# A change to a kernel

A Trainium2 kernel in raw Bass. Each change is traced through the code before it is run; then its result is given, and at the end why.

## The inputs

From the reference program:

~~~python
kernel_name = 'mk_metaformer_d1_conv_nhwc384_r4_dcdbd2'
~~~

The reference program's inputs, by name, type and shape:

~~~text
x: float32 [16, 56, 56, 96]
L0_conv_A: float32 [96, 96]
L0_conv_Bm: float32 [96, 96]
L0_conv_Cm: float32 [96, 96]
L0_conv_ln1_w: float32 [96]
L0_conv_ln1_b: float32 [96]
L0_conv_ln2_w: float32 [96]
L0_conv_ln2_b: float32 [96]
L0_conv_W1: float32 [96, 384]
L0_conv_b1: float32 [384]
L0_conv_W2: float32 [384, 96]
L0_conv_b2: float32 [96]
L0_ffn_gate_w: float32 [96, 4]
L0_ffn_gate_b: float32 [4]
L0_ffn_w1: float32 [4, 96, 384]
L0_ffn_b1: float32 [4, 384]
L0_ffn_w2: float32 [4, 384, 96]
L0_ffn_b2: float32 [4, 96]
~~~

## The kernel

This version passes the check below. Parts that the changes do not touch are left out, as marked.

~~~python
from contextlib import ExitStack
import concourse.bass as bass
from concourse import mybir
F32 = mybir.dt.float32
F32R = mybir.dt.float32r
I32 = mybir.dt.int32
U32 = mybir.dt.uint32
ALU = mybir.AluOpType
ACT = mybir.ActivationFunctionType
AX_X = mybir.AxisListType.X
P = 128
WIN = 7
TILES = WIN * WIN
SUBS = 8
C = 96
TOK = SUBS * P
BANK = 512
HALF_SUBS = SUBS // 2
HID = 384
KB = HID // P
EXPERTS = 4
N = TILES * TOK
EPS_C, EPS_1, EPS_T = 1e-6, 1e-5, 1e-5
COL_B, COL_W1, COL_E = 0, C, C + HID
WCOLS = COL_E + EXPERTS * HID
KR = C + 2
CG = C + EXPERTS
CGX = CG + EXPERTS
COL_X2, COL_BELOW, COL_T, COL_ID = 0, C, C + EXPERTS, 2 * C + EXPERTS
ROW = COL_ID + 1
PAIRS = ((0, 1), (0, 2), (0, 3), (1, 2), (1, 3), (2, 3))
TYPES = len(PAIRS)
BLK = BANK
BSUBS = BLK // P
BLOCKS = N // BLK + TYPES - 1
STRIDE = N + BLK
SPARE = TYPES * STRIDE
SPARE_BLOCKS = TYPES - 1
NOWHERE = float(1 << 20)
E_HI, E_LO, E_DHI, E_DLO, E_B2 = 0, HID, 2 * HID, 2 * HID + KB * C, 2 * HID + 2 * KB * C
# ... lines 41 to 46 stand in the diff
UNITS = 2 * KB
PART_RING = 5
UP_RING = 4
AHEAD = 3
IN_RING = 4
EW_RING = 4
# ... lines 53 to 55 left out
LN_R, LN_X, LN_T = 0, 1, 2
# ... lines 57 to 62 left out
def tile(t):
    return 0 <= t < TILES
def periods():
    return range(-3, TILES + 2)
class Region:
    def __init__(self):
        self.freed = None
    def take(self, pe, sem, value):
# ... lines 71 to 77 stand in the diff
    def ps(name, shape):
        return ctx.enter_context(nc.psum_tensor(name, shape, F32))
# ... lines 80 to 85 stand in the diff
        turn_ps = ps("turn_ps", [P, TOK])
        mix_ps = ps("mix_ps", [P, TOK])
        up_ps = ps("up_ps", [P, 2, BANK])
        y_ps = ps("y_ps", [P, BANK])
        tok_ps = ps("tok_ps", [P, BANK])
        mix_tok = mix_ps[:, :].rearrange("p (b n) -> p b n", b=2)[:, :, 0:HALF_SUBS * CGX].rearrange(
            "p b (s c) -> p b s c", s=HALF_SUBS)
# ... lines 93 to 98 stand in the diff
        w_lo = sb("w_lo", [P, WCOLS - COL_W1], F32R)
        a_aug = sb("a_aug", [C, CG])
        c_aug = sb("c_aug", [CG, CGX])
        gate_raw = sb("gate_raw", [C, EXPERTS])
        gate_bias = sb("gate_bias", [P, EXPERTS])
        d_mlp = sb("d_mlp", [P, KB, CG])
        d_raw = sb("d_raw", [P, KB * EXPERTS, C])
        d_hi = sb("d_hi", [P, KB * EXPERTS, C], F32R)
        d_lo = sb("d_lo", [P, KB * EXPERTS, C], F32R)
        b2_col = sb("b2_col", [P, 1 + EXPERTS])
# ... lines 109 to 114 stand in the diff
        ids0 = sb("ids0", [P, SUBS])
        restart = sb("restart", [P, TYPES, SUBS])
        tau7 = sb("tau7", [P, TYPES + 1])
        steps512 = sb("steps512", [P, TYPES, N // BLK])
        part_no = sb("part_no", [P, 1])
        expert_cols = sb("expert_cols", [P, EXPERTS])
# ... lines 121 to 127 stand in the diff
        x_xr = sb("x_xr", [P, 2, SUBS, CG])
        y_hi = sb("y_hi", [KR, TOK], F32R)
        y_lo = sb("y_lo", [C, TOK], F32R)
        g = sb("g", [P, G_RING, BANK])
        y_sb = sb("y_sb", [CG, 2, BANK])
        rows = sb("rows", [P, ROW_RING, SUBS, ROW])
        stats = sb("stats", [P, 3, SUBS, 6])
        moment = sb("moment", [P, 3, SUBS, 2])
        var_eps = sb("var_eps", [P, 3, SUBS])
# ... lines 137 to 144 stand in the diff
        beaten = sb("beaten", [P, SUBS, EXPERTS, EXPERTS])
        rank = sb("rank", [P, SUBS, EXPERTS])
# ... lines 147 to 152 stand in the diff
        place_sum = sb("place_sum", [P, SUBS])
        pos = sb("pos", [P, ROW_RING, SUBS], U32)
        found = sb("found", [P, TYPES])
        over = sb("over", [P, TYPES, N // BLK])
        n_blk = sb("n_blk", [P, TYPES + 1])
        last_blk = sb("last_blk", [P, TYPES + 1])
        first_blk = sb("first_blk", [P, TYPES + 1])
        nth = sb("nth", [P, TYPES + 1])
        mine = sb("mine", [P, TYPES + 1])
        picked = sb("picked", [P, 3, TYPES + 1])
# ... lines 163 to 167 left out
        pad_at = sb("pad_at", [1, TYPES], I32)
# ... lines 169 to 180 left out
        idx = sb("idx", [P, OUT_RING, BSUBS], U32)
        out_sb = sb("out_sb", [P, OUT_RING, BSUBS, C])
        b_row = rows[0:1, :, :, :].rearrange("p a s c -> p (a s c)")[:, 0:WCOLS]
# ... lines 184 to 203 stand in the diff
        base_set, score_counted = sem("base_set"), sem("score_counted")
        var_ok = [sem(f"var_ok{k}") for k in range(3)]
        rstd_r_ok, rstd_xt_ok = sem("rstd_r_ok"), sem("rstd_xt_ok")
        id_ok = sem("id_ok")
        scattered = [sem(f"scattered{i}") for i in range(ROW_RING)]
        table_step, table_turned, table_ok, pairs_spread, pair_ok = (
            sem(n) for n in ("table_step", "table_turned", "table_ok", "pairs_spread", "pair_ok"))
        spare_set, padded = sem("spare_set"), sem("padded")
        ew_loaded = [sem(f"ew_loaded{i}") for i in range(EW_RING)]
        dw_loaded = [sem(f"dw_loaded{i}") for i in range(EW_RING)]
        rows_loaded = [sem(f"rows_loaded{i}") for i in range(IN_RING)]
        t_turned, t_hi_ok, t_lo_ok = sem("t_turned"), sem("t_hi_ok"), sem("t_lo_ok")
        up2_done, gelu2_done, hi_done, lo_done, down2_done = (
            sem(n) for n in ("up2_done", "gelu2_done", "hi_done", "lo_done", "down2_done"))
        y2_copied, y2_turned, ex_ok, weight_step, weight_ok, combined, idx_ok = (
            sem(n) for n in ("y2_copied", "y2_turned", "ex_ok", "weight_step", "weight_ok", "combined", "idx_ok"))
        stored = [sem(f"stored{i}") for i in range(OUT_RING)]
# ... lines 221 to 227 left out
        def up_bank(n):
            return (turn_ps[:, half(0)], turn_ps[:, half(1)], up_ps[:, 0, :], up_ps[:, 1, :])[n % UP_RING]
        def y2_bank(q):
            return mix_ps[0:C, half(q % 2)]
        @block.sync
        def _(sp):
            def load_x(t):
                if t >= X_RING:
# ... lines 236 to 243 stand in the diff
                sp.dma_start(sorted_rows[at:at + BLK, :].rearrange("(p s) c -> p (s c)", s=BSUBS),
                             pad_rows[:, :, :].rearrange("p s c -> p (s c)")).then_inc(spare_set, 16)
            sp.wait_ge(later_prep, 2)
            sp.wait_ge(act_prep, 2)
            sp.wait_ge(bias_rows, 48)
            for e in range(EXPERTS):
                r, c, d = slice(e * P, (e + 1) * P), slice(HID * (1 + e), HID * (2 + e)), slice(KB * e, KB * (e + 1))
                for at, src in ((E_HI, f(w_hi[:, c])), (E_LO, f(w_lo[:, c])),
                                (E_DHI, f(d_hi[:, d, :]).rearrange("p k c -> p (k c)")),
# ... lines 253 to 260 stand in the diff
                sp.dma_start(sorted_rows[bass.ds(at, BLK), :].rearrange("(p s) c -> p (s c)", s=BSUBS),
                             pad_rows[:, :, :].rearrange("p s c -> p (s c)")).then_inc(padded, 16)
            sp.wait_ge(expert_saved, 16 * 5 * EXPERTS)
            sp.wait_ge(spare_set, 16 * SPARE_BLOCKS)
            sp.wait_ge(padded, 16 * TYPES)
            for i in range(ROW_RING):
                sp.wait_ge(scattered[i], 16 * SUBS * len(range(i, TILES, ROW_RING)))
            def load_rows(b):
                if b >= IN_RING:
                    sp.wait_ge(combined, 2 * (b - IN_RING) + 2)
                at = sp.value_load(table[0:1, b:b + 1], min_val=0, max_val=SPARE + (SPARE_BLOCKS - 1) * BLK)
                sp.dma_start(rows2[:, b % IN_RING, :, :].rearrange("p s c -> p (s c)"),
                             sorted_rows[bass.ds(at, BLK), :].rearrange("(p s) c -> p (s c)", s=BSUBS)).then_inc(
                                 rows_loaded[b % IN_RING], 16)
            def expert_at(q):
                b, i = q // 2, q % 2
                return sp.value_load(table[0:1, (1 + i) * P + b:(1 + i) * P + b + 1], min_val=0, max_val=(EXPERTS - 1) * P)
            def load_up(q):
                if q >= EW_RING:
                    sp.wait_ge(up2_done, KB * (q - EW_RING + 1))
                at = expert_at(q)
                sp.dma_start(f(ew[:, q % EW_RING, 0:E_DHI]), expert_w[bass.ds(at, P), 0:E_DHI]).then_inc(ew_loaded[q % EW_RING], 16)
            def load_down(q):
                if q >= EW_RING:
                    sp.wait_ge(y2_copied, q - EW_RING + 1)
                at = expert_at(q)
                sp.dma_start(f(ew[:, q % EW_RING, E_DHI:EW]), expert_w[bass.ds(at, P), E_DHI:EW]).then_inc(
# ... lines 288 to 301 left out
        def _(pool):
# ... lines 303 to 326 left out
            pool.memset(pad_rows[:, :, COL_ID:ROW], NOWHERE).then_inc(const_step, 1)
            for k, (a, b) in enumerate(PAIRS):
                pool.memset(vec[:, 1, k:k + 1], float(P * a))
                ins = pool.memset(vec[:, 2, k:k + 1], float(P * b))
            ins.then_inc(const_step, 1)
            pool.memset(vec[:, 2, TYPES:TYPES + 1], float(P)).then_inc(const_step, 1)
            pool.tensor_scalar(tau7[:, :], tau7[:, :], float(STRIDE), 0.0, ALU.mult, ALU.add).then_inc(const_step, 1)
            pool.wait_ge(const_step, 20)
            pool.tensor_scalar(base[:, :], tau7[:, 0:TYPES], 1.0, -1.0, ALU.mult, ALU.add).then_inc(const_step, 1)
# ... lines 336 to 341 left out
            def rstd_of_x_and_t(t):
                if tile(t):
                    pool.wait_ge(var_ok[LN_X], t + 1)
# ... lines 345 to 351 stand in the diff
            def scatter(t, subs):
                r = t % ROW_RING
                if subs[0] == 0:
                    pool.wait_ge(pos_step, POS_STEPS * (t + 1))
                    pool.wait_ge(t_n_ok, t + 1)
                    pool.tensor_scalar(rows[:, r, :, COL_ID], ids0[:, :], 1.0, float(t * TOK), ALU.mult, ALU.add).then_inc(id_ok, 1)
                    pool.wait_ge(id_ok, t + 1)
                for s in subs:
                    pool.indirect_dma_start(
                        out=sorted_rows[:, :], out_offset=bass.IndirectOffsetOnAxis(ap=pos[:, r, s:s + 1], axis=0),
                        in_=rows[:, r, s, :], in_offset=None).then_inc(scattered[r], 16)
# ... lines 363 to 369 left out
            def powers(b):
# ... lines 371 to 373 left out
                pool.tensor_tensor(ex[:, b % 2, :, :], euler[:, :].rearrange("p (s e) -> p s e", s=BSUBS),
                                   rows2[:, b % IN_RING, :, COL_BELOW:COL_T], ALU.pow).then_inc(ex_ok, 1)
# ... lines 376 to 389 left out
        def _(act):
            act.dma_start(w_raw[:, COL_B:COL_W1], up_w[:, COL_B:COL_W1]).then_inc(first_loaded, 16)
            act.dma_start(ln_col[:, :], ln_wb[:, :]).then_inc(first_loaded, 16)
            act.dma_start(w_raw[:, COL_W1:COL_E], up_w[:, COL_W1:COL_E]).then_inc(first_loaded, 16)
            act.dma_start(b_row[:, COL_W1:], up_b[:, :]).then_inc(first_loaded, 16)
            act.dma_start(gate_raw[:, :], gate_w[:, :]).then_inc(first_loaded, 16)
            act.dma_start(turned[:, :], turned_w[:, :]).then_inc(first_loaded, 16)
            act.wait_ge(ones_set, 1)
            act.dma_start(a_aug[:, 0:C], state_w[:, 0:C]).then_inc(first_loaded, 16)
            act.dma_start(c_aug[0:C, 0:C], state_w[:, C:]).then_inc(first_loaded, 16)
            act.dma_start(b2_col[0:C, :], down_b[:, :]).then_inc(mlp_loaded, 16)
            act.dma_start(d_mlp[:, :, 0:C], mlp_down_w.rearrange("(s p) c -> p s c", p=P)).then_inc(mlp_loaded, 16)
            act.dma_start(gate_bias[:, :], gate_b[:, :]).then_inc(mlp_loaded, 16)
            act.dma_start(w_raw[:, COL_E:], up_w[:, COL_E:]).then_inc(later_loaded, 16)
            act.dma_start(d_raw[:, :, :], down_w.rearrange("(s p) c -> p s c", p=P)).then_inc(later_loaded, 16)
            def biases():
                act.wait_ge(prep, PREP_STEPS)
                act.dma_start(b_aug[C:C + 1, 0:C], b_row[:, COL_B:COL_W1]).then_inc(bias_rows, 16)
                act.dma_start(f(w_hi[C:C + 1, :]), f(b_hi)).then_inc(bias_rows, 16)
                act.dma_start(f(w_hi[C + 1:KR, :]), f(b_lo)).then_inc(bias_rows, 16)
            def expert_parts():
# ... lines 411 to 426 stand in the diff
                    act.wait_ge(xr_turned, t)
                for s in range(SUBS):
                    ins = act.activation(xr_n[:, s, :], mix_tok[:, s // HALF_SUBS, s % HALF_SUBS, 0:C], ACT.Identity,
                                         scale=rstd_r[:, t % 2, s:s + 1], bias=shift_r[:, s:s + 1])
# ... lines 431 to 439 stand in the diff
                act.wait_ge(up_done, n + 1)
                if n >= G_RING:
                    act.wait_ge(down_done, n - G_RING + 1)
                act.activation(g[:, n % G_RING, :], up_ps[:, n % 2, :], ACT.Gelu).then_inc(gelu_done, 1)
            def copy_y(t, h):
# ... lines 445 to 448 left out
                if m == 0:
                    act.wait_ge(gate_sums, GATE_SUMS)
                act.activation(y_sb[:, m % 2, :], y_ps[0:CG, :], ACT.Identity, bias=b2_col[0:CG, 0:1]).then_inc(y_copied, 1)
            for p in periods():
                r = p + 1
                if tile(p):
                    act.wait_ge(xr_turned, p + 1)
# ... lines 456 to 463 stand in the diff
                        act.wait_ge(xr_summed, r)
                    act.copy(h_t[:, :], mix_ps[0:CG, :]).then_inc(h_t_ok, 1)
# ... lines 466 to 473 stand in the diff
                    gelu(p, 2)
                    gelu(p, 3)
                    copy_y(p, 0)
                    gelu(p, 4)
                if tile(r):
# ... lines 479 to 489 stand in the diff
                if tile(p):
                    copy_y(p, 1)
# ... lines 492 to 496 left out
            def part_hi(n):
# ... lines 498 to 500 left out
                act.copy(g_hi[:, n % PART_RING, :], g[:, n % G_RING, :]).then_inc(hi_done, 1)
            def t_hi(b):
# ... lines 503 to 505 left out
                act.copy(y_hi[0:C, half(b % 2)], y_ps[0:C, :]).then_inc(t_hi_ok, 1)
            def copy_y2(q):
# ... lines 508 to 510 left out
                act.activation(y_sb[0:C, q % 2, :], y2_bank(q), ACT.Identity,
                               bias=f(ew[0:C, q % EW_RING, E_B2:E_B2 + 1])).then_inc(y2_copied, 1)
# ... lines 513 to 528 left out
        def _(dve):
            dve.memset(a_aug[:, C:CG], 0.0)
            dve.memset(c_aug[:, :], 0.0)
            dve.memset(b2_col[C:P, :], 0.0).then_inc(ones_set, 1)
            dve.memset(b_aug[C:C + 1, :], 0.0).then_inc(ones_set, 1)
            dve.memset(var_eps[:, :, :], 1.0).then_inc(ones_set, 1)
            dve.memset(f(w_hi[C:P, :]), 0.0).then_inc(ones_set, 1)
            dve.memset(f(w_lo[C:P, :]), 0.0).then_inc(ones_set, 1)
            dve.memset(x_t[C:C + 1, :], 1.0).then_inc(ones_set, 1)
# ... lines 538 to 544 stand in the diff
                dve.tensor_tensor(b_row[:, COL_W1:COL_E], turn_ps[0:1, BANK:BANK + HID], b_row[:, COL_W1:COL_E],
                                  ALU.add).then_inc(prep, 1)
                dve.wait_ge(prep, 4)
                dve.tensor_copy(b_hi, b_row[:, COL_W1:]).then_inc(prep, 1)
                dve.tensor_copy(w_hi[0:C, 0:HID], w_sc[:, COL_W1:]).then_inc(prep, 1)
                dve.wait_ge(prep, 6)
                dve.tensor_tensor(b_lo, b_row[:, COL_W1:], f(b_hi), ALU.subtract).then_inc(prep, 1)
                dve.tensor_tensor(w_lo[0:C, 0:HID], w_sc[:, COL_W1:], f(w_hi[0:C, 0:HID]), ALU.subtract).then_inc(prep, 1)
                dve.wait_ge(ones_set, 7)
                dve.wait_ge(const_step, CONSTS)
# ... lines 555 to 560 stand in the diff
                dve.wait_ge(mlp_loaded, 16 * MLP_LOADS)
                dve.tensor_copy(c_aug[C:CG, CG:CGX], ident[C:CG, C:CG])
                dve.tensor_copy(c_aug[0:C, C:CG], mix_ps[0:C, BANK:BANK + EXPERTS])
                dve.tensor_copy(b2_col[C:CG, 0:1], mix_ps[C:CG, BANK + (1 + KB) * EXPERTS:BANK + (1 + KB) * EXPERTS + 1])
                dve.tensor_copy(d_mlp[:, :, C:CG], mix_ps[:, BANK + EXPERTS:BANK + (1 + KB) * EXPERTS].rearrange(
                    "p (k e) -> p k e", k=KB)).then_inc(gate_sums, 1)
            def later_weights():
                dve.wait_ge(act_prep, 2)
                dve.tensor_tensor(w_lo[0:C, HID:], w_raw[:, COL_E:], f(w_hi[0:C, HID:]), ALU.subtract).then_inc(later_prep, 1)
                dve.tensor_tensor(d_lo[:, :, :], d_raw[:, :, :], f(d_hi[:, :, :]), ALU.subtract).then_inc(later_prep, 1)
            def in_stats(k, t, src):
                for s in range(SUBS):
                    ins = dve.bn_stats(stats[:, k, s, :], src(s))
                ins.then_inc(stats_ok[k], 1)
            def variance(k, t, used):
                dve.wait_ge(stats_ok[k], t + 1)
                for s in range(SUBS):
                    ins = dve.bn_aggr(moment[:, k, s, :], stats[:, k, s, :])
                ins.then_inc(moment_ok[k], 1)
# ... lines 580 to 582 left out
                dve.tensor_scalar(var_eps[:, k, :], moment[:, k, :, 1], LN_SCALE[k], LN_EPS[k], ALU.mult, ALU.add).then_inc(
                    var_ok[k], 1)
            def take_xr(t):
# ... lines 586 to 588 left out
                dve.tensor_tensor(dst[:, :, :, C:CG], mix_tok[:, :, :, CG:CGX],
                                  dev_x[:, t % DEV_RING, :].rearrange("p (b s) -> p b s", b=2).unsqueeze(3).to_broadcast(
                                      [P, 2, HALF_SUBS, EXPERTS]), ALU.mult).then_inc(in_gate_ok, 1)
                dve.tensor_tensor(dst[:, :, :, 0:C], mix_tok[:, :, :, 0:C],
                                  x_in[:, t % X_RING, :, :].rearrange("p (b s) c -> p b s c", b=2), ALU.add)
                dve.wait_ge(in_gate_ok, t + 1)
                dve.tensor_tensor(dst[:, :, :, C:CG], mix_tok[:, :, :, C:CG], dst[:, :, :, C:CG], ALU.add).then_inc(x_xr_ok, 1)
            def shift_of_r(t):
                dve.wait_ge(rstd_r_ok, t + 1)
                if t >= 1:
# ... lines 599 to 619 stand in the diff
                if h == 0 and t >= ROW_RING:
                    dve.wait_ge(scattered[t % ROW_RING], 16 * SUBS * (t // ROW_RING))
                dve.wait_ge(x_xr_ok, t + 1)
                dve.tensor_tensor(rows[:, t % ROW_RING, s, COL_X2:COL_T], tok_y, x_xr[:, t % 2, s, :], ALU.add).then_inc(x2_ok, 1)
            def gate(t):
                def after(n):
                    dve.wait_ge(gate_step, GATE_STEPS * t + n)
                r = t % ROW_RING
                dve.tensor_tensor(score[:, :, :], rows[:, r, :, COL_BELOW:COL_T],
                                  rstd_xt[:, t % 2, 1, :].unsqueeze(2).to_broadcast([P, SUBS, EXPERTS]), ALU.mult).then_inc(gate_step, 1)
                after(1)
                dve.tensor_tensor(score[:, :, :], score[:, :, :], gate_bias[:, :].unsqueeze(1).to_broadcast([P, SUBS, EXPERTS]),
                                  ALU.add).then_inc(gate_step, 1)
                after(2)
                dve.tensor_reduce(top[:, :], score[:, :, :], AX_X, ALU.max).then_inc(gate_step, 1)
                for e in range(EXPERTS):
# ... lines 636 to 638 left out
                    if e < EXPERTS - 1:
                        dve.tensor_tensor(beaten[:, :, e, e + 1:], score[:, :, e + 1:],
                                          score[:, :, e:e + 1].to_broadcast([P, SUBS, EXPERTS - 1 - e]), ALU.is_gt)
                after(3)
                dve.tensor_tensor(rows[:, r, :, COL_BELOW:COL_T], score[:, :, :],
                                  top[:, :].unsqueeze(2).to_broadcast([P, SUBS, EXPERTS]), ALU.subtract).then_inc(gate_step, 1)
                after(4)
                dve.tensor_reduce(rank[:, :, :], beaten[:, :, :, :], AX_X, ALU.add).then_inc(gate_step, 1)
# ... lines 647 to 650 left out
                for e in range(EXPERTS - 1):
                    n = EXPERTS - 1 - e
                    ins = dve.tensor_tensor(of_pair[:, k:k + n, :].rearrange("p k s -> p s k"), kept[:, :, e + 1:],
                                            kept[:, :, e:e + 1].to_broadcast([P, SUBS, n]), ALU.mult)
                    k += n
                ins.then_inc(gate_step, 1)
                after(7)
                if t >= 1:
# ... lines 659 to 664 stand in the diff
                dve.wait_ge(ranked, t + 1)
                if t >= 1:
                    dve.wait_ge(base_set, t)
                dve.tensor_tensor(offset[:, :], tok_ps[:, 0:TYPES], base[:, :], ALU.add).then_inc(pos_step, 1)
                after(1)
                dve.tensor_tensor(base[:, :], tok_ps[:, TYPES:2 * TYPES], base[:, :], ALU.add).then_inc(base_set, 1)
                dve.tensor_tensor(place[:, :, :], count[:, :, :], offset[:, :].unsqueeze(2).to_broadcast([P, TYPES, SUBS]),
                                  ALU.add).then_inc(pos_step, 1)
                after(2)
                dve.tensor_tensor(place[:, :, :], place[:, :, :], of_pair[:, :, :], ALU.mult).then_inc(pos_step, 1)
                after(3)
                dve.tensor_reduce(place_sum[:, :], place[:, :, :].rearrange("p k s -> p s k"), AX_X, ALU.add).then_inc(pos_step, 1)
                after(4)
                dve.tensor_copy(pos[:, t % ROW_RING, :], place_sum[:, :]).then_inc(pos_step, 1)
            for p in periods():
                r = p + 1
                if tile(p):
                    dve.wait_ge(y_hi_ok, p + 1)
                    dve.tensor_tensor(y_lo[:, :], turn_ps[0:C, :], f(y_hi[0:C, :]), ALU.subtract).then_inc(y_lo_ok, 1)
# ... lines 684 to 688 left out
                if tile(p + 3):
                    t = p + 3
                    dve.wait_ge(x_loaded[t % X_RING], 16 * (t // X_RING + 1))
                    in_stats(LN_X, t, lambda s: x_in[:, t % X_RING, s, :])
                    variance(LN_X, t, (rstd_xt_ok, t))
# ... lines 694 to 698 left out
                if tile(r):
                    dve.wait_ge(xr_summed, r + 1)
                    in_stats(LN_R, r, lambda s: mix_tok[:, s // HALF_SUBS, s % HALF_SUBS, 0:C])
                    variance(LN_R, r, (rstd_r_ok, r))
                    take_xr(r)
                    shift_of_r(r)
                if tile(p - 2):
# ... lines 706 to 719 stand in the diff
                return ap.to_broadcast(shape)
            dve.wait_ge(base_set, TILES)
            dve.wait_ge(const_step, CONSTS)
            dve.memset(n_blk[:, TYPES:], float(BLOCKS))
            dve.tensor_tensor(found[:, :], base[:, :], tau7[:, 0:TYPES], ALU.subtract).then_inc(table_step, 1)
            dve.tensor_scalar(pad_at[:, :], base[0:1, :], 1.0, None, ALU.add).then_inc(table_ok, 1)
            after(1)
            dve.scalar_tensor_tensor(over[:, :, :], in0=wide(found[:, :].unsqueeze(2), [P, TYPES, N // BLK]), scalar=1.0,
                                     in1=steps512[:, :, :], op0=ALU.add, op1=ALU.is_gt).then_inc(table_step, 1)
            after(2)
            dve.tensor_reduce(n_blk[:, 0:TYPES], over[:, :, :], AX_X, ALU.add).then_inc(table_step, 1)
            after(3)
            dve.tensor_tensor_scan(last_blk[:, :], ones[:, 0:TYPES + 1], n_blk[:, :], 0.0, ALU.mult, ALU.add).then_inc(table_step, 1)
            after(4)
            dve.tensor_tensor(first_blk[:, :], last_blk[:, :], n_blk[:, :], ALU.subtract).then_inc(table_step, 1)
            after(5)
            dve.tensor_scalar(nth[:, :], first_blk[:, :], -1.0, part_no[:, 0:1], ALU.mult, ALU.add).then_inc(table_step, 1)
# ... lines 737 to 739 left out
            dve.scalar_tensor_tensor(mine[:, :], in0=nth[:, :], scalar=0.0, in1=mine[:, :], op0=ALU.is_ge,
                                     op1=ALU.mult).then_inc(table_step, 1)
            dve.scalar_tensor_tensor(vec[:, 0, :], in0=nth[:, :], scalar=float(BLK), in1=tau7[:, :], op0=ALU.mult,
                                     op1=ALU.add).then_inc(table_step, 1)
            after(9)
            dve.tensor_tensor(picked[:, :, :], vec[:, :, :], wide(mine[:, :].unsqueeze(1), [P, 3, TYPES + 1]),
                              ALU.mult).then_inc(table_step, 1)
            after(10)
            dve.tensor_reduce(blk[:, :], picked[:, :, :], AX_X, ALU.add).then_inc(table_step, 1)
            dve.wait_ge(table_turned, 1)
            dve.tensor_copy(table[:, :], turn_ps[0:1, 0:3 * P]).then_inc(table_ok, 1)
# ... lines 751 to 753 left out
            dve.tensor_tensor(spread[:, :, :], wide(ident[:, 0:BLOCKS + 1].unsqueeze(2), [P, BLOCKS + 1, 2 * EXPERTS]),
                              wide(pair_1h[:, :, :].rearrange("p a e -> p (a e)").unsqueeze(1), [P, BLOCKS + 1, 2 * EXPERTS]),
                              ALU.mult).then_inc(table_step, 1)
# ... lines 757 to 787 left out
            def combine(q):
# ... lines 789 to 796 left out
                for s in range(BSUBS):
                    ins = dve.scalar_tensor_tensor(dst[:, s, :], in0=tok_ps[:, s * C:(s + 1) * C],
                                                   scalar=weight[:, b % 2, s, i:i + 1], in1=src[:, s, :],
                                                   op0=ALU.mult, op1=ALU.add)
                ins.then_inc(combined, 1)
# ... lines 802 to 805 left out
            dve.tensor_copy(pair_of[:, :, :, :].rearrange("p b a e -> p (b a e)")[:, 0:(BLOCKS + 1) * EXPERTS],
                            mix_ps[:, 0:(BLOCKS + 1) * EXPERTS]).then_inc(pair_ok, 1)
            dve.tensor_copy(pair_of[:, :, :, :].rearrange("p b a e -> p (b a e)")[:, (BLOCKS + 1) * EXPERTS:],
                            mix_ps[:, BANK:BANK + (BLOCKS + 1) * EXPERTS]).then_inc(pair_ok, 1)
# ... lines 810 to 826 left out
        def _(pe):
            turn, tok = Region(), Region()
            pe.wait_ge(first_loaded, 16 * FIRST_LOADS)
            pe.matmul(turn_ps[0:1, 0:C], ln_col[:, 1:2], w_raw[:, COL_B:COL_W1], start=True, stop=True)
            turn.take(pe, prep, 4)
# ... lines 832 to 838 stand in the diff
            at = lambda n: slice(BANK + n * EXPERTS, BANK + (n + 1) * EXPERTS)
            pe.matmul(mix_ps[0:C, at(0)], turned[:, 0:C], gw, start=True, stop=True)
            for k in range(KB):
                pe.matmul(mix_ps[:, at(1 + k)], turned[:, C + k * P:C + (k + 1) * P], gw, start=True, stop=True)
            pe.matmul(mix_ps[0:CG, BANK + (1 + KB) * EXPERTS:BANK + (1 + KB) * EXPERTS + 1], b_aug[0:C, :], b2_col[0:C, 0:1],
                      start=True, stop=True).then_inc(gate_sums, 1)
            def to_channels(src):
                for s in range(SUBS):
                    ins = pe.transpose(turn_ps[0:C, sub(s)], src[:, s, :], ident[:, :])
                return ins
            def up(t, u):
                n, h, k = UNITS * t + u, u // KB, u % KB
                if u == 0:
                    pe.wait_ge(y_lo_ok, t + 1)
                if n == 0:
                    pe.wait_ge(bias_rows, 48)
                if n >= 2:
                    pe.wait_ge(gelu_done, n - 1)
                c = sub(k)
                pe.matmul(up_ps[:, n % 2, :], w_hi[0:KR, c], y_hi[:, half(h)], start=True, stop=False)
                pe.matmul(up_ps[:, n % 2, :], w_hi[0:C, c], y_lo[:, half(h)], start=False, stop=False)
                pe.matmul(up_ps[:, n % 2, :], w_lo[0:C, c], y_hi[0:C, half(h)], start=False, stop=True).then_inc(up_done, 1)
            def down(t, u):
# ... lines 862 to 865 left out
                pe.matmul(y_ps[0:CG, :], d_mlp[:, k, :], g[:, n % G_RING, :], start=(k == 0), stop=(k == KB - 1)).then_inc(
                    down_done, 1)
            def turn_y(t, h):
# ... lines 869 to 871 left out
                for s in range(HALF_SUBS):
                    ins = pe.transpose(tok_y[:, s, :], y_sb[:, m % 2, sub(s)], ident[0:CG, 0:CG])
                ins.then_inc(y_turned, 1)
            def from_state(r):
                if r == 0:
                    pe.wait_ge(gate_sums, GATE_SUMS)
                if r >= 1:
                    pe.wait_ge(h_t_ok, r)
# ... lines 880 to 883 left out
            def from_input(r):
                pe.wait_ge(x_t_ok, r + 1)
                if r == 0:
                    pe.wait_ge(bias_rows, 48)
                for h in range(2):
                    ins = pe.matmul(mix_ps[0:CG, half(h)], b_aug[:, :], x_t[:, half(h)], start=(r == 0), stop=True)
                ins.then_inc(h_summed, 1)
            def sum_xr(r):
                pe.wait_ge(h_t_ok, r + 1)
                for s in range(SUBS):
                    ins = pe.matmul(mix_tok[:, s // HALF_SUBS, s % HALF_SUBS, :], h_t[:, sub(s)], c_aug[:, :], start=True, stop=True)
                ins.then_inc(xr_summed, 1)
            for p in periods():
# ... lines 897 to 899 left out
                    from_input(r)
                if tile(p):
                    up(p, 0)
# ... lines 903 to 912 stand in the diff
                    down(p, 0)
                    up(p, 2)
                    down(p, 1)
# ... lines 916 to 928 stand in the diff
                if tile(r):
                    turn.take(pe, y_lo_ok, r + 1)
                    pe.wait_ge(xr_n_ok, r + 1)
                    to_channels(xr_n).then_inc(xr_turned, 1)
# ... lines 933 to 935 left out
            turn.take(pe, table_ok, 2)
            for i in range(3):
                ins = pe.transpose(turn_ps[0:1, sub(i)], blk[:, i:i + 1], ident[:, :])
            ins.then_inc(table_turned, 1)
# ... lines 940 to 942 left out
            pe.matmul(mix_ps[:, 0:n], ones[:, :], each[:, 0:n], start=True, stop=True)
            pe.matmul(mix_ps[:, BANK:BANK + n], ones[:, :], each[:, n:], start=True, stop=True).then_inc(pairs_spread, 1)
            def turn_t(b):
# ... lines 946 to 948 left out
                for s in range(BSUBS):
                    ins = pe.transpose(y_ps[0:C, sub(s)], rows2[:, b % IN_RING, s, COL_T:COL_ID], ident[:, :])
                ins.then_inc(t_turned, 1)
# ... lines 952 to 965 left out
            def down2(n):
# ... lines 967 to 974 left out
                part = n % PART_RING
                pe.matmul(y2_bank(q), hi, g_hi[:, part, :], start=(k == 0), stop=False)
                pe.matmul(y2_bank(q), lo, g_hi[:, part, :], start=False, stop=False)
                pe.matmul(y2_bank(q), hi, g_lo[:, part, :], start=False, stop=(k == KB - 1)).then_inc(down2_done, 1)
            def turn_y2(q):
# ... lines 980 to 982 left out
                for s in range(BSUBS):
                    ins = pe.transpose(tok_ps[:, s * C:(s + 1) * C], y_sb[0:C, q % 2, sub(s)], ident[0:C, 0:C])
                ins.then_inc(y2_turned, 1)
# ... lines 986 to 1002 left out
def kernel(**inputs):
# ... lines 1004 to 1008 left out
    ffn = lambda n: a["L0_ffn_" + n]
    B, H, W, ch = a["x"].shape
# ... lines 1011 to 1016 stand in the diff
        "mlp_down_w": conv("W2"),
        "down_w": np.concatenate([*ffn("w2")], axis=0),
        "gate_w": ffn("gate_w"),
        "up_b": np.concatenate([conv("b1"), *ffn("b1")]).reshape(1, -1),
        "gate_b": np.tile(ffn("gate_b").reshape(1, -1), (P, 1)),
        "down_b": np.stack([conv("b2"), *ffn("b2")], axis=1),
        "ln_wb": np.stack([conv(n) for n in ("ln1_w", "ln1_b", "ln2_w", "ln2_b")], axis=1),
# ... lines 1024 to 1026 left out
    for n, v in laid.items():
        v = np.ascontiguousarray(v)
        arrays[f"in_{n}"] = v
        args.append(nc.dram_tensor(f"in_{n}", v.shape, mybir.dt.from_np(v.dtype), kind="ExternalInput").ap())
    out = nc.dram_tensor("out_0", (TILES, P, SUBS * C), F32, kind="ExternalOutput").ap()
    build_program(nc, *args, out)
# ... lines 1033 to 1035 left out
~~~

## The check

Each version is built for the chip and then run in the instruction-level simulator with its race detector on. The run must end, and the outputs must be finite and agree with the reference within bounds. A version can fail by a data race, a semaphore race, a deadlock, NaN or inf, wrong values, a read of memory that it has not written, or a refusal by the build. The simulator fills memory that was never written with NaN and refuses most reads of bytes that still belong to an earlier tile.

## Change 1, to the kernel above

~~~diff
--- before.py
+++ after.py
@@ -41,6 +41,7 @@
 EW = E_B2 + 1
 EW_PITCH = EW + 1
 X_RING = 5
+XT_RING = 2
 DEV_RING = 4
 G_RING = 4
 ROW_RING = 3
@@ -71,7 +72,7 @@
         if self.freed is not None:
             pe.wait_ge(*self.freed)
         self.freed = (sem, value)
-def build_program(nc, x, up_w, state_w, turned_w, mlp_down_w, down_w, gate_w, up_b, gate_b, down_b, ln_wb, out):
+def build_program(nc, x, x_chan, up_w, state_w, turned_w, mlp_down_w, down_w, gate_w, up_b, gate_b, down_b, ln_wb, out):
     ctx = ExitStack()
     def sb(name, shape, dt=F32):
         return ctx.enter_context(nc.sbuf_tensor(name, shape, dt))
@@ -80,6 +81,7 @@
     def sem(name):
         return ctx.enter_context(nc.semaphore(name))
     sorted_rows = nc.dram_tensor("sorted_rows", (SPARE + SPARE_BLOCKS * BLK, ROW), F32, kind="Internal").ap()
+    rstd_rows = nc.dram_tensor("rstd_rows", (TILES, TOK), F32, kind="Internal").ap()
     expert_w = nc.dram_tensor("expert_w", (EXPERTS * P, EW), F32, kind="Internal").ap()
     out_rows = out.rearrange("t p (s c) -> (t p s) c", c=C)
     with ctx:
@@ -93,6 +95,7 @@
         tok_y = tok_ps[:, 0:HALF_SUBS * CG].rearrange("p (s c) -> p s c", s=HALF_SUBS)
         w_raw = sb("w_raw", [C, WCOLS])
         w_sc = sb("w_sc", [C, COL_E])
+        b_sc = sb("b_sc", [C, C])
         b_aug = sb("b_aug", [C + 1, CG])
         turned = sb("turned", [C, C + HID])
         w_hi = sb("w_hi", [P, WCOLS - COL_W1], F32R)
@@ -109,6 +112,8 @@
         ln_col = sb("ln_col", [C, 4])
         ident = sb("ident", [P, P])
         earlier = sb("earlier", [P, P])
+        earlier_r = sb("earlier_r", [P, P], F32R)
+        ones_r = sb("ones_r", [P, P], F32R)
         ones = sb("ones", [P, P])
         neg_half = sb("neg_half", [P, 2, SUBS])
         euler = sb("euler", [P, BSUBS * EXPERTS])
@@ -121,7 +126,8 @@
         vec = sb("vec", [P, 3, TYPES + 1])
         pad_rows = sb("pad_rows", [P, BSUBS, ROW])
         x_in = sb("x_in", [P, X_RING, SUBS, C])
-        x_n = sb("x_n", [P, 2, SUBS, C])
+        x_raw_t = sb("x_raw_t", [C, XT_RING, TOK])
+        rstd_t = sb("rstd_t", [C, TOK])
         x_t = sb("x_t", [C + 1, TOK])
         h_t = sb("h_t", [CG, TOK])
         xr_n = sb("xr_n", [P, SUBS, C])
@@ -137,8 +143,7 @@
         rstd_r = sb("rstd_r", [P, 2, SUBS])
         rstd_xt = sb("rstd_xt", [P, 2, 2, SUBS])
         shift_r = sb("shift_r", [P, SUBS])
-        shift_x = sb("shift_x", [P, 2, SUBS])
-        shift_t = sb("shift_t", [P, HALF_SUBS])
+        shift_t = sb("shift_t", [P, SUBS])
         dev_x = sb("dev_x", [P, DEV_RING, SUBS])
         score = sb("score", [P, SUBS, EXPERTS])
         top = sb("top", [P, SUBS])
@@ -147,6 +152,7 @@
         kept = sb("kept", [P, SUBS, EXPERTS])
         of_pair = sb("of_pair", [P, TYPES, SUBS])
         count = sb("count", [P, TYPES, SUBS])
+        count_r = sb("count_r", [P, TYPES], F32R)
         base = sb("base", [P, TYPES])
         offset = sb("offset", [P, TYPES])
         place = sb("place", [P, TYPES, SUBS])
@@ -184,20 +190,22 @@
         b_hi, b_lo = (ap[0:1, :, :].rearrange("p a n -> p (a n)")[:, 0:WCOLS - COL_W1] for ap in (g_hi, g_lo))
         first_loaded, later_loaded = sem("first_loaded"), sem("later_loaded")
         x_loaded = [sem(f"x_loaded{i}") for i in range(X_RING)]
+        x_t_loaded = [sem(f"x_t_loaded{i}") for i in range(XT_RING)]
+        rstd_saved, rstd_t_loaded = sem("rstd_saved"), sem("rstd_t_loaded")
         const_step = sem("const_step")
         ones_set = sem("ones_set")
         prep, act_prep, later_prep = sem("prep"), sem("act_prep"), sem("later_prep")
         bias_sums, bias_rows, gate_sums = sem("bias_sums"), sem("bias_rows"), sem("gate_sums")
         expert_saved, mlp_loaded = sem("expert_saved"), sem("mlp_loaded")
-        x_turned, h_summed, xr_summed, xr_turned = (sem(n) for n in ("x_turned", "h_summed", "xr_summed", "xr_turned"))
+        h_summed, xr_summed, xr_turned = (sem(n) for n in ("h_summed", "xr_summed", "xr_turned"))
         up_done, down_done, y_turned = sem("up_done"), sem("down_done"), sem("y_turned")
         ranked = sem("ranked")
-        x_n_ok, x_t_ok, h_t_ok, y_hi_ok = sem("x_n_ok"), sem("x_t_ok"), sem("h_t_ok"), sem("y_hi_ok")
+        x_t_ok, h_t_ok, y_hi_ok = sem("x_t_ok"), sem("h_t_ok"), sem("y_hi_ok")
         gelu_done, y_copied, t_n_ok = sem("gelu_done"), sem("y_copied"), sem("t_n_ok")
         stats_ok = [sem(f"stats_ok{k}") for k in range(3)]
         moment_ok = [sem(f"moment_ok{k}") for k in range(3)]
         dev_ok = sem("dev_ok")
-        shift_x_ok, shift_r_ok, shift_t_ok = sem("shift_x_ok"), sem("shift_r_ok"), sem("shift_t_ok")
+        shift_r_ok, shift_t_ok, count_ok = sem("shift_r_ok"), sem("shift_t_ok"), sem("count_ok")
         xr_n_ok, in_gate_ok, x_xr_ok = sem("xr_n_ok"), sem("in_gate_ok"), sem("x_xr_ok")
         y_lo_ok, x2_ok = sem("y_lo_ok"), sem("x2_ok")
         gate_step, pos_step = sem("gate_step"), sem("pos_step")
@@ -236,8 +244,22 @@
                     sp.wait_ge(x_xr_ok, t - X_RING + 1)
                 sp.dma_start(x_in[:, t % X_RING, :, :].rearrange("p s c -> p (s c)"), x[t, :, :]).then_inc(
                     x_loaded[t % X_RING], 16)
+            def load_x_t(t):
+                if t >= XT_RING:
+                    sp.wait_ge(x_t_ok, t - XT_RING + 1)
+                sp.dma_start(x_raw_t[:, t % XT_RING, :], x_chan[t, :, :]).then_inc(x_t_loaded[t % XT_RING], 16)
+            def turn_rstd(t):
+                sp.wait_ge(rstd_xt_ok, t + 1)
+                sp.dma_start(rstd_rows[t, :].rearrange("(p s) -> p s", s=SUBS), rstd_xt[:, t % 2, 0, :]).then_inc(rstd_saved, 16)
+                if t >= 1:
+                    sp.wait_ge(x_t_ok, t)
+                sp.wait_ge(rstd_saved, 16 * (t + 1))
+                sp.dma_start(rstd_t[:, :], rstd_rows[t:t + 1, :].to_broadcast([C, TOK])).then_inc(rstd_t_loaded, 16)
             for t in range(X_RING):
                 load_x(t)
+                if t < XT_RING:
+                    load_x_t(t)
+                    turn_rstd(t)
             sp.wait_ge(const_step, CONSTS)
             for i in range(SPARE_BLOCKS):
                 at = SPARE + i * BLK
@@ -253,8 +275,11 @@
                                 (E_DLO, f(d_lo[:, d, :]).rearrange("p k c -> p (k c)")), (E_B2, b2_col[:, 1 + e:2 + e])):
                     sp.dma_start(expert_w[r, at:at + src.shape[-1]], src,
                                  allow_slow_non_contiguous=at == E_B2).then_inc(expert_saved, 16)
-            for t in range(X_RING, TILES):
-                load_x(t)
+            for t in range(XT_RING, TILES):
+                load_x_t(t)
+                if t + X_RING - XT_RING < TILES:
+                    load_x(t + X_RING - XT_RING)
+                turn_rstd(t)
             sp.wait_ge(table_ok, 2)
             for k in range(TYPES):
                 at = sp.value_load(pad_at[0:1, k:k + 1], min_val=0, max_val=SPARE - BLK)
@@ -345,7 +370,7 @@
                 if tile(t - 4):
                     pool.wait_ge(var_ok[LN_T], t - 3)
                 if 2 <= t < TILES + 2:
-                    pool.wait_ge(x_n_ok, t - 1)
+                    pool.wait_ge(rstd_saved, 16 * (t - 1))
                 if tile(t - 6):
                     pool.wait_ge(t_n_ok, t - 5)
                 pool.tensor_tensor(rstd_xt[:, t % 2, :, :], var_eps[:, LN_X:, :], neg_half[:, :, :], ALU.pow).then_inc(rstd_xt_ok, 1)
@@ -411,16 +436,6 @@
                 act.wait_ge(later_loaded, 16 * LATER_LOADS)
                 act.copy(w_hi[0:C, HID:], w_raw[:, COL_E:]).then_inc(act_prep, 1)
                 act.copy(d_hi[:, :, :], d_raw[:, :, :]).then_inc(act_prep, 1)
-            def normalise_x(t, part):
-                if part == 0:
-                    act.wait_ge(shift_x_ok, t + 1)
-                    if t >= 2:
-                        act.wait_ge(x_turned, t - 1)
-                for s in range(part * HALF_SUBS, (part + 1) * HALF_SUBS):
-                    ins = act.activation(x_n[:, t % 2, s, :], x_in[:, t % X_RING, s, :], ACT.Identity,
-                                         scale=rstd_xt[:, t % 2, 0, s:s + 1], bias=shift_x[:, t % 2, s:s + 1])
-                if part == 1:
-                    ins.then_inc(x_n_ok, 1)
             def normalise_xr(t):
                 act.wait_ge(shift_r_ok, t + 1)
                 if t >= 1:
@@ -431,9 +446,9 @@
                 ins.then_inc(xr_n_ok, 1)
             def normalise_rows(t):
                 act.wait_ge(shift_t_ok, t + 1)
-                for s in range(HALF_SUBS, SUBS):
+                for s in range(SUBS):
                     ins = act.activation(rows[:, t % ROW_RING, s, COL_T:COL_ID], rows[:, t % ROW_RING, s, COL_X2:COL_BELOW], ACT.Identity,
-                                         scale=rstd_xt[:, t % 2, 1, s:s + 1], bias=shift_t[:, s - HALF_SUBS:s - HALF_SUBS + 1])
+                                         scale=rstd_xt[:, t % 2, 1, s:s + 1], bias=shift_t[:, s:s + 1])
                 ins.then_inc(t_n_ok, 1)
             def gelu(t, u):
                 n = UNITS * t + u
@@ -456,8 +471,6 @@
                     if p >= 1:
                         act.wait_ge(up_done, UNITS * p)
                     act.copy(y_hi[0:C, :], turn_ps[0:C, :]).then_inc(y_hi_ok, 1)
-                if tile(p + 2):
-                    normalise_x(p + 2, 0)
                 if tile(r):
                     act.wait_ge(h_summed, r + 1)
                     if r >= 1:
@@ -466,8 +479,6 @@
                 if tile(p):
                     gelu(p, 0)
                     gelu(p, 1)
-                if tile(p + 2):
-                    normalise_x(p + 2, 1)
                 if tile(p - 2):
                     normalise_rows(p - 2)
                 if tile(p):
@@ -479,11 +490,6 @@
                     normalise_xr(r)
                 if tile(p):
                     gelu(p, 5)
-                if tile(p + 2):
-                    act.wait_ge(x_turned, p + 3)
-                    if p + 2 >= 1:
-                        act.wait_ge(h_summed, p + 2)
-                    act.copy(x_t[0:C, :], turn_ps[0:C, :]).then_inc(x_t_ok, 1)
                 if p == -3:
                     biases()
                     expert_parts()
@@ -538,7 +544,7 @@
             dve.memset(f(y_hi[C:KR, :]), 1.0).then_inc(ones_set, 1)
             def first_weights():
                 dve.wait_ge(first_loaded, 16 * FIRST_LOADS)
-                dve.tensor_scalar(b_aug[0:C, 0:C], w_raw[:, COL_B:COL_W1], ln_col[:, 0:1], None, ALU.mult).then_inc(prep, 1)
+                dve.tensor_scalar(b_sc[:, :], w_raw[:, COL_B:COL_W1], ln_col[:, 0:1], None, ALU.mult).then_inc(prep, 1)
                 dve.tensor_scalar(w_sc[:, COL_W1:], w_raw[:, COL_W1:COL_E], ln_col[:, 2:3], None, ALU.mult).then_inc(prep, 1)
                 dve.wait_ge(bias_sums, 1)
                 dve.tensor_copy(b_row[:, COL_B:COL_W1], turn_ps[0:1, 0:C]).then_inc(prep, 1)
@@ -555,6 +561,10 @@
                 dve.tensor_copy(vec[:, 0, :], tau7[:, :]).then_inc(prep, 1)
             def centred_weights():
                 dve.wait_ge(gate_sums, 1)
+                dve.tensor_copy(earlier_r[:, :], earlier[:, :]).then_inc(count_ok, 1)
+                dve.tensor_copy(ones_r[:, :], ones[:, :]).then_inc(count_ok, 1)
+                dve.scalar_tensor_tensor(b_aug[0:C, 0:C], in0=mix_ps[0:C, EXPERTS:CG], scalar=-1.0 / C, in1=b_sc[:, :],
+                                         op0=ALU.mult, op1=ALU.add)
                 dve.scalar_tensor_tensor(b_aug[0:C, C:CG], in0=mix_ps[0:C, 0:EXPERTS], scalar=-1.0 / C, in1=gate_raw[:, :],
                                          op0=ALU.mult, op1=ALU.add).then_inc(gate_sums, 1)
                 dve.wait_ge(gate_sums, 3)
@@ -599,21 +609,21 @@
                     dve.wait_ge(xr_n_ok, t)
                 dve.scalar_tensor_tensor(shift_r[:, :], in0=moment[:, LN_R, :, 0], scalar=-1.0, in1=rstd_r[:, t % 2, :],
                                          op0=ALU.mult, op1=ALU.mult).then_inc(shift_r_ok, 1)
-            def shift_of_x(t):
-                if t >= 2:
-                    dve.wait_ge(x_n_ok, t - 1)
-                dve.scalar_tensor_tensor(shift_x[:, t % 2, :], in0=moment[:, LN_X, :, 0], scalar=-1.0, in1=rstd_xt[:, t % 2, 0, :],
-                                         op0=ALU.mult, op1=ALU.mult).then_inc(shift_x_ok, 1)
+            def deviation_of_x(t):
                 dve.tensor_tensor(dev_x[:, t % DEV_RING, :], var_eps[:, LN_X, :], rstd_xt[:, t % 2, 0, :], ALU.mult).then_inc(dev_ok, 1)
             def shift_of_rows(t):
                 if t >= 1:
                     dve.wait_ge(t_n_ok, t)
-                dve.scalar_tensor_tensor(shift_t[:, :], in0=moment[:, LN_T, HALF_SUBS:, 0], scalar=-1.0,
-                                         in1=rstd_xt[:, t % 2, 1, HALF_SUBS:], op0=ALU.mult, op1=ALU.mult).then_inc(shift_t_ok, 1)
-            def normalise_rows(t):
-                for s in range(HALF_SUBS):
-                    ins = dve.tensor_scalar(rows[:, t % ROW_RING, s, COL_T:COL_ID], rows[:, t % ROW_RING, s, COL_X2:COL_BELOW],
-                                            moment[:, LN_T, s, 0:1], rstd_xt[:, t % 2, 1, s:s + 1], ALU.subtract, ALU.mult)
+                dve.scalar_tensor_tensor(shift_t[:, :], in0=moment[:, LN_T, :, 0], scalar=-1.0,
+                                         in1=rstd_xt[:, t % 2, 1, :], op0=ALU.mult, op1=ALU.mult).then_inc(shift_t_ok, 1)
+            def scale_x(t):
+                i = t % XT_RING
+                dve.wait_ge(x_t_loaded[i], 16 * (t // XT_RING + 1))
+                dve.wait_ge(rstd_t_loaded, 16 * (t + 1))
+                if t >= 1:
+                    dve.wait_ge(h_summed, t)
+                dve.tensor_tensor(x_t[0:C, :].rearrange("c (s p) -> c s p", s=SUBS), x_raw_t[:, i, :].rearrange("c (s p) -> c s p", s=SUBS),
+                                  rstd_t[:, :].rearrange("c (p s) -> c s p", s=SUBS), ALU.mult).then_inc(x_t_ok, 1)
             def add_x2(t, h):
                 m, s = 2 * t + h, slice(HALF_SUBS * h, HALF_SUBS * (h + 1))
                 dve.wait_ge(y_turned, m + 1)
@@ -659,6 +669,8 @@
                     dve.wait_ge(ranked, t)
                 dve.tensor_tensor_scan(count[:, :, :].rearrange("p k s -> p (k s)"), restart[:, :, :].rearrange("p k s -> p (k s)"),
                                        of_pair[:, :, :].rearrange("p k s -> p (k s)"), 0.0, ALU.mult, ALU.add).then_inc(score_counted, 1)
+                dve.wait_ge(score_counted, t + 1)
+                dve.tensor_copy(count_r[:, :], count[:, :, SUBS - 1]).then_inc(count_ok, 1)
             def positions(t):
                 def after(n):
                     dve.wait_ge(pos_step, POS_STEPS * t + n)
@@ -706,14 +718,15 @@
                     positions(p - 2)
                 if tile(p):
                     add_x2(p, 0)
+                if tile(p + 2):
+                    scale_x(p + 2)
                 if tile(p + 3) or tile(p - 1):
                     dve.wait_ge(rstd_xt_ok, p + 4)
                 if tile(p + 3):
-                    shift_of_x(p + 3)
+                    deviation_of_x(p + 3)
                 if tile(p - 1):
                     shift_of_rows(p - 1)
                     gate(p - 1)
-                    normalise_rows(p - 1)
             def after(n):
                 dve.wait_ge(table_step, n)
             def wide(ap, shape):
@@ -832,7 +845,8 @@
             pe.matmul(turn_ps[0:1, BANK:BANK + HID], ln_col[:, 3:4], w_raw[:, COL_W1:COL_E],
                       start=True, stop=True).then_inc(bias_sums, 1)
             pe.wait_ge(const_step, CONSTS)
-            pe.matmul(mix_ps[0:C, 0:EXPERTS], ones[0:C, 0:C], gate_raw[:, :], start=True, stop=True).then_inc(gate_sums, 1)
+            pe.matmul(mix_ps[0:C, 0:EXPERTS], ones[0:C, 0:C], gate_raw[:, :], start=True, stop=True)
+            pe.matmul(mix_ps[0:C, EXPERTS:CG], ones[0:C, 0:C], b_sc[:, :], start=True, stop=True).then_inc(gate_sums, 1)
             pe.wait_ge(gate_sums, 2)
             pe.wait_ge(mlp_loaded, 16 * MLP_LOADS)
             gw = b_aug[0:C, C:CG]
@@ -903,10 +917,9 @@
                     up(p, 1)
                 if tile(p - 2):
                     tok.take(pe, base_set, p - 1)
-                    pe.wait_ge(score_counted, p - 1)
-                    pe.matmul(tok_ps[:, 0:TYPES], earlier[:, :], count[:, :, SUBS - 1], start=True, stop=True)
-                    pe.matmul(tok_ps[:, TYPES:2 * TYPES], ones[:, :], count[:, :, SUBS - 1], start=True, stop=True).then_inc(
-                        ranked, 1)
+                    pe.wait_ge(count_ok, p + 1)
+                    pe.matmul(tok_ps[:, 0:TYPES], earlier_r[:, :], count_r[:, :], start=True, stop=True)
+                    pe.matmul(tok_ps[:, TYPES:2 * TYPES], ones_r[:, :], count_r[:, :], start=True, stop=True).then_inc(ranked, 1)
                 if tile(r):
                     sum_xr(r)
                 if tile(p):
@@ -916,13 +929,8 @@
                     up(p, 3)
                     down(p, 2)
                     up(p, 4)
+                    up(p, 5)
                     down(p, 3)
-                    up(p, 5)
-                if tile(p + 2):
-                    turn.take(pe, x_t_ok, p + 3)
-                    pe.wait_ge(x_n_ok, p + 3)
-                    to_channels(x_n[:, (p + 2) % 2, :, :]).then_inc(x_turned, 1)
-                if tile(p):
                     turn_y(p, 0)
                     down(p, 4)
                     down(p, 5)
@@ -1011,6 +1019,7 @@
     win = a["x"].reshape(B, H // WIN, WIN, W // WIN, WIN, ch).transpose(2, 4, 0, 1, 3, 5)
     laid = {
         "x": win.reshape(TILES, P, SUBS * C),
+        "x_chan": win.reshape(TILES, P, SUBS, C).transpose(0, 3, 2, 1).reshape(TILES, C, TOK),
         "up_w": np.concatenate([conv("Bm"), conv("W1"), *ffn("w1")], axis=1),
         "state_w": np.concatenate([conv("A"), conv("Cm")], axis=1),
         "turned_w": np.concatenate([conv("Cm").T, conv("W2").T], axis=1),
~~~

### Trace

1. The hunks in order.
- Constants and signature: `XT_RING = 2`, new input `x_chan`, new DRAM `rstd_rows`.
- SBUF: `b_sc`, `earlier_r`, `ones_r`, `x_raw_t`, `rstd_t`, `count_r` added; `x_n` and `shift_x` removed; `shift_t` widened to 8.
- Semaphores: `x_t_loaded[2]`, `rstd_saved`, `rstd_t_loaded`, `count_ok` added; `x_turned`, `x_n_ok`, `shift_x_ok` removed.
- SP: `load_x_t`, `turn_rstd`, and a new order of loads.
- Pool: the rstd guard is now `rstd_saved`.
- ACT: `normalise_x` and the `x_t` copy are gone; `normalise_rows` covers all 8 subs.
- DVE: `b_sc` takes the scaled B; `centred_weights` also builds `b_aug[0:C, 0:C]`; `scale_x` writes `x_t`; `count_r` is copied.
- PE: new column-sum matmul on `b_sc` into `mix_ps[0:C, 4:100]`; ranking uses F32R operands; the x transposes are gone; `up(p, 5)` precedes `down(p, 3)`.
- Host: `x_chan` layout.

2. Layout of `x_chan`. The host array is (tile, P, SUBS, C), transposed to (tile, C, SUBS, P), so a column is s*128+p. `rstd_rows` holds p*8+s, and `scale_x` reads `rstd_t` as `"c (p s) -> c s p"`. Column s*128+p meets rstd p*8+s, so the values agree.

3. Algebra. x_t is now raw x times rstd, without the mean. Is the mean lost? `b_aug = -1/C * colsum + b_sc` has zero column sums, so the mean drops out. The gate columns were already centred. `ones[0:C,0:C]` against `b_sc` gives the column sum on all 96 rows, in columns 4 to 99, one bank. The second `start=True` clears bits and not data, as the Trainium skill's PSUM page states, so columns 0:4 survive.

4. SP ring, first trips. `turn_rstd(0)` waits `rstd_xt_ok` 1, writes DRAM, waits `rstd_saved` 16, loads `rstd_t`. `load_x(1)` follows. DVE at p=-2 needs x tile 1 (available), then `scale_x(0)` raises `x_t_ok` to 1. `turn_rstd(1)` waits `rstd_xt_ok` 2 and `x_t_ok` 1, both reachable. At p=-1 DVE needs x tile 2, loaded after `turn_rstd(1)`, and `scale_x(1)` waits `h_summed` 1 from PE's r=0. No cycle so far.

5. SP ring, middle trip p=10. `scale_x(12)` needs SP iteration 12: `load_x_t(12)` waits `x_t_ok` 11 (p=8), `load_x(15)` waits `x_xr_ok` 11 (take_xr(10), p=9), `turn_rstd(12)` waits `rstd_xt_ok` 13 (p=9) and `x_t_ok` 12 (p=9). All lie earlier. At the last tile 48 the same counts hold and `load_x` is skipped. SP's waits on `later_prep` before iteration 2 depend on a call of `later_weights` that is left out; both omitted spans of the DVE loop before `scale_x` would allow it in time.

6. Could a DMA count be met by a different transfer? `rstd_saved` is waited to 16*(t+1) before the next save. `rstd_t_loaded` for t+1 is issued after `x_t_ok` t+1, which itself followed 16*(t+1). `x_t_loaded[i]` is reissued only after `x_t_ok` t-1. One transfer per semaphore is in flight.

7. Reuse of `rstd_xt[:, t % 2, ...]`. Pool call t=2 waits `rstd_saved` 16, call t=50 waits 16*49. DVE's `deviation_of_x(t)` precedes the variance that call t+2 waits for. ACT's reads of plane 1 by tile t-6 are covered by `t_n_ok` t-5. It closes.

8. Rows. ACT's `normalise_rows(t)` waits `shift_t_ok` t+1, after x2 was written. It reads columns 0:96 and writes 100:196, while `gate` works in 96:100. `scatter` waits both `pos_step` and `t_n_ok`. The removed DVE half leaves no gap.

9. Ranking. `count_ok` is 2 after weights, then +1 per gate. PE for tile p-2 waits p+1, which is 2+(p-1): exact. `count_r` is rewritten only after `ranked` t, and `count` is read for it after `score_counted` t+1. Counts up to 8 are small integers. The Trainium skill does not say whether an F32R moving width of 6 is restricted; 6 is even and both operands are F32R.

10. Turn region. The takes are now `prep` 4, then `y_lo_ok` 1, 2, ... For r=0 PE waits `prep` 4, after DVE read the bias sums. For r=1 it waits `y_lo_ok` 1, after ACT and DVE read. It closes. `up(p, 5)` waits `gelu_done` 6p+4, which needs gelus 0..3 only, and gelu 3 needs `down_done` 6p; no cycle with `down(p, 3)` moved behind.

11. Who writes `b_sc` before PE reads it? DVE: `dve.tensor_scalar(b_sc[:, :], ...).then_inc(prep, 1)`, inside `first_weights` after `first_loaded`. PE's stream up to the read:
- `pe.wait_ge(first_loaded, 16 * FIRST_LOADS)`
- matmul of `ln_col[:, 1:2]` on `w_raw`
- `turn.take(pe, prep, 4)`
- matmul of `ln_col[:, 3:4]`, inc `bias_sums`
- `pe.wait_ge(const_step, CONSTS)`
- matmul on `gate_raw`, then the matmul on `b_sc`.
Does `turn.take(pe, prep, 4)` wait? `freed` is None at the first take, so it only records (prep, 4); the wait is emitted at the next take, in the r=0 transposes.

12. Does `const_step` carry the order? Its printed increments are Pool's memsets and scalars, and DVE itself waits for `CONSTS` later in `first_weights`. No printed Pool line waits on `prep`; some Pool constant lines are left out. `bias_sums` runs from PE to DVE, the wrong direction. The other operand, `gate_raw`, was a DMA load covered by `first_loaded`; `b_sc` is not. Formerly the scaled B went straight to `b_aug` and PE read it only after `gate_sums` 2, which DVE raises. The new reader stands before that wait.

13. So PE may read `b_sc` while, or before, DVE writes it, once both have passed `first_loaded`. The engines have separate streams and only a semaphore orders them. If PE is early the memory is unwritten and NaN would flow into `b_aug`; if late the values are right, but the pair remains unordered either way.

14. Rest. `b_aug[0:C, 0:C]` has no increment of its own, but the next DVE instruction raises `gate_sums`, and DVE is strict FIFO. SBUF growth is about 7.5 KiB; the total cannot be formed from the printed lines.

15. Weighing. The rings, counts and algebra close. One fault stands: the matmul on `b_sc` with no wait on `prep`. It is unordered on every schedule, whereas unwritten memory is only met if PE is early. The forecast is a data race on `b_sc` between DVE's write and PE's read. The remaining doubt is a left-out line that ties `const_step` to `prep`.

Verdict before the run: it fails with a data race (chance of passing: 17 in 100).

### Result

The version read memory that it had not written, or went out of bounds.

~~~text
RuntimeError: Attempt to read data for sbuf tensor b_sc (id: 8) accessed memory that's uninitialized
~~~

## Trying a fix

Steps 11 to 13 found this fault. The message names the SBUF tensor `b_sc` as uninitialized at a read, which fits PE's matmul into `mix_ps[0:C, EXPERTS:CG]`. That read needs the first increment of `prep`, so PE must wait for `prep` 1 directly before it.

~~~diff
--- before.py
+++ after.py
@@ -847,4 +847,5 @@
             pe.wait_ge(const_step, CONSTS)
             pe.matmul(mix_ps[0:C, 0:EXPERTS], ones[0:C, 0:C], gate_raw[:, :], start=True, stop=True)
+            pe.wait_ge(prep, 1)
             pe.matmul(mix_ps[0:C, EXPERTS:CG], ones[0:C, 0:C], b_sc[:, :], start=True, stop=True).then_inc(gate_sums, 1)
             pe.wait_ge(gate_sums, 2)
~~~

DVE raises `prep` to 1 when its write of `b_sc` completes, and that write needs nothing from PE, so the wait orders the read and closes no cycle. Later increments of `prep` follow the counted one on DVE. The other reader of `b_sc`, in `centred_weights`, follows DVE's own waits on `prep`. The main risk is a fault hidden until now in the new rings, such as the unprinted place of `later_weights`; their printed counts close. Chance of passing: 80 in 100.

The patched version passed the check.

The run confirms that `pe.wait_ge(prep, 1)` before the matmul cures the fault and that the printed rings close in the simulator; the patched version was not run on a chip. The wait adds no more order than the read needs: it holds PE only until DVE has written `b_sc`. It need not stand directly before the read, as the try says: a place earlier in PE's queue would order the read too, since the counted write needs nothing from PE. It gives up no part of the change. No other printed read of `b_sc` needs mending.

## Why change 1 failed

The deciding rule is on the Trainium skill's architecture page: engines run independent instruction streams, and only semaphores order them. In the kernel before the change the scaled B went straight to `b_aug`. PE's first read of that tensor stood behind `pe.wait_ge(gate_sums, 2)`, which DVE raises later in its queue. On a chip, a PE that came first would take column sums of leftover bytes into `b_aug`.

The trace in hindsight. Steps 11 to 13 found the cause. Step 15 went wrong in ranking it: "unwritten memory is only met if PE is early" was taken as the lesser case, so a data race was chosen. `b_sc` has a single write and this is its first read, so a PE that comes early meets an unwritten read. The printed DVE queue leaves room for that order: before `first_weights` it holds memsets of `w_hi[C:P, :]` and `w_lo[C:P, :]`, 1,920 columns each, while PE waits only for loads and constants. The printed lines do not fix the timing, because some of Pool's constant lines are left out, so they gave no ground for ranking the unwritten read lower.

Step 13 expected NaN to flow into `b_aug`; the checker refuses the read first.

Step 14's growth is 7,528 bytes per partition, about 7.35 KiB, not 7.5. Its reading of the `b_aug[0:C, 0:C]` write holds: the next DVE instruction in the queue raises `gate_sums` on its completion, and PE waits for that. The patched version keeps those lines.

To carry over. When a change gives an intermediate a new buffer and adds an earlier reader on another engine, find a wait before that read, direct or through a chain of other engines' waits, that is met only once the write has completed, and do not count a `Region.take` whose `freed` is None. If the buffer has one write and this is its first read, weigh an unwritten read against a race by comparing what is queued ahead of the writer with what the reader waits for.
